# A change to a kernel

A Trainium2 kernel in Tile for eight cores. Each change is traced through the code before it is run; then its result is given, and at the end why.

## The inputs

From the reference program:

~~~python
kernel_name = 'mk_adaln_d2_jaxref_r8_20d611'
~~~

The reference program's inputs, by name, type and shape, before any split over the cores:

~~~text
L0_attn_x: bfloat16 [8, 256, 256]
L0_attn_Wq: bfloat16 [256, 256]
L0_attn_Wk: bfloat16 [256, 64]
L0_attn_Wv: bfloat16 [256, 64]
L0_attn_Wo: bfloat16 [256, 256]
L0_ffn_W1: bfloat16 [1024, 256]
L0_ffn_W2: bfloat16 [256, 1024]
L0_ffn_W3: bfloat16 [1024, 256]
L0_c: bfloat16 [8, 256]
L0_wmod: bfloat16 [256, 1536]
L1_attn_Wq: bfloat16 [256, 2048]
L1_attn_bq: bfloat16 [2048]
L1_attn_Wk: bfloat16 [256, 128]
L1_attn_bk: bfloat16 [128]
L1_attn_Wv: bfloat16 [256, 128]
L1_attn_bv: bfloat16 [128]
L1_attn_Wo: bfloat16 [2048, 256]
L1_attn_bo: bfloat16 [256]
L1_ffn_gate_w: bfloat16 [16, 256]
L1_ffn_w13: bfloat16 [16, 352, 256]
L1_ffn_w2: bfloat16 [16, 256, 176]
L1_ffn_sw13: bfloat16 [704, 256]
L1_ffn_sw2: bfloat16 [256, 352]
L1_c: bfloat16 [8, 256]
L1_wmod: bfloat16 [256, 1536]
~~~

## The kernel

This version passes the check below. Parts that the changes do not touch are left out, as marked.

~~~python
import contextlib
import numpy as np
import ml_dtypes
from concourse import mybir
import concourse.bass as bass
BF = mybir.dt.bfloat16
F32 = mybir.dt.float32
ALU = mybir.AluOpType
ACTF = mybir.ActivationFunctionType
AX = mybir.AxisListType
SOLO = False
FALLBACK = True
# ... lines 13 to 18 stand in the diff
    return {"L0_attn_x": (b, None, None), "L0_c": (b, None), "L1_c": (b, None)}
def _consts():
    p = np.arange(128)
    t = np.arange(256)
    theta = (1.0 / 10000.0 ** (np.arange(0, 8, 2, dtype=np.float32) / 8)).astype(np.float32)
    ang = t[None, :].astype(np.float32) * theta[p % 4][:, None]
    cs = np.concatenate([np.cos(ang), np.sin(ang)], axis=1).astype(np.float32)
    ident = np.eye(128)
    had = np.array([[(-1.0) ** bin(i & j).count("1") for j in range(128)] for i in range(128)])
    tri = np.where(t[None, :128] >= p[:, None], 0.0, -30000.0)
    hsel = (p[:, None] // 8 == np.arange(16)[None, :]).astype(np.float32)
    cb = np.concatenate([ident, had, tri, hsel, np.zeros((128, 112))], axis=1).astype(ml_dtypes.bfloat16)
    rep = np.zeros((64, 2, 4, 128), np.float32)
    for m in range(2):
        for j in range(4):
            for gg in range(4):
# ... lines 35 to 37 left out
def kernel(tc, ins, outs):
    nc = tc.nc
    V, S, G, T = nc.vector, nc.scalar, nc.gpsimd, nc.tensor
# ... lines 41 to 45 left out
    with contextlib.ExitStack() as es:
        es.enter_context(nc.allow_non_contiguous_dma(reason="small transposed vectors"))
        sb = es.enter_context(tc.sbuf_pool(name="sb", bufs=1))
        wk = es.enter_context(tc.sbuf_pool(name="wk", bufs=3))
        at = es.enter_context(tc.sbuf_pool(name="at", bufs=10))
        pp = es.enter_context(tc.psum_pool(name="pp", bufs=6))
        dr = es.enter_context(tc.tile_pool(name="dr", bufs=1, space=bass.MemoryType.DRAM))
        shared = {}
        def bank(dt=F32, name="bk"):
            if dt in shared:
                return shared[dt]
            return pp.tile([128, 512 if dt == F32 else 1024], dt, tag="b", name=name)
        def cbank(name):
            return pp.tile([128, 512], F32, tag="c", bufs=2, name=name)
# ... lines 60 to 64 left out
        wm = [sb.tile([128, 2, 1536], BF, name=f"wm{l}") for l in range(2)]
        wmd = [ins[f"L{l}_wmod"].rearrange("(k p) n -> p k n", p=128) for l in range(2)]
# ... lines 67 to 72 left out
        D = nc.sync.dma_start
        DT = nc.sync.dma_start_transpose
        D(out=x[:], in_=ins["L0_attn_x"][0].rearrange("(i p) d -> p i d", p=128))
        D(out=cT[:, 0, :], in_=ins["L0_c"].rearrange("o (k p) -> p (o k)", p=128))
        D(out=wkk[:], in_=ins["L0_attn_Wk"].rearrange("(k p) n -> p k n", p=128))
        D(out=wm[0][:, :, 0:512], in_=wmd[0][:, :, 0:512])
        D(out=wq[:], in_=ins["L0_attn_Wq"].rearrange("(k p) n -> p k n", p=128))
        D(out=cb[:], in_=cb_d[:, :])
        D(out=cs[:], in_=cs_d[:, :].rearrange("p (a t) -> p a t", a=2))
        D(out=rep[:], in_=rep_d[:, :].rearrange("p (a n) -> p a n", a=8))
        D(out=wv[:], in_=ins["L0_attn_Wv"].rearrange("(k p) n -> p k n", p=128))
        D(out=wm[0][:, :, 512:1536], in_=wmd[0][:, :, 512:1536])
        w2t = sb.tile([128, 8, 256], BF, name="w2t")
        DT(out=w2t[:], in_=ins["L0_ffn_W2"][:, :])
        ident, had, tri, hsel = cb[:, 0:128], cb[:, 128:256], cb[:, 256:384], cb[:, 384:400]
        wo0 = sb.tile([128, 2, 256], BF, name="wo0")
        D(out=wo0[:], in_=ins["L0_attn_Wo"].rearrange("(k p) n -> p k n", p=128))
# ... lines 90 to 100 stand in the diff
        D(out=wv1[:], in_=ins["L1_attn_Wv"].rearrange("(k p) n -> p k n", p=128))
        bcol = sb.tile([128, 2], BF, name="bcol")
        D(out=bcol[:, 0:1], in_=ins["L1_attn_bk"].rearrange("(p o) -> p o", o=1))
        D(out=bcol[:, 1:2], in_=ins["L1_attn_bv"].rearrange("(p o) -> p o", o=1))
        brow = sb.tile([1, 256], BF, name="brow")
        D(out=brow[:], in_=ins["L1_attn_bo"].rearrange("(o n) -> o n", o=1))
        w2n = sb.tile([128, 16, 2, 176], BF, name="w2n")
        D(out=w2n[:], in_=ins["L1_ffn_w2"].rearrange("e (p k) i -> p e (k i)", k=2).rearrange("p e (k i) -> p e k i", k=2))
# ... lines 109 to 111 left out
        for f in range(2):
            for s_ in range(2):
                D(out=w13d[f, s_], in_=w13s[f, s_])
        sw2n = sb.tile([128, 2, 384], BF, name="sw2n")
        D(out=sw2n[:, :, 0:352], in_=ins["L1_ffn_sw2"].rearrange("(p k) i -> p k i", k=2))
# ... lines 117 to 129 left out
        zt = sb.tile([128, 512], BF, name="zt")
        V.memset(zt[:], 0.0)
# ... lines 132 to 134 left out
        G.memset(vaug[:], 1.0)
        cw = sb.tile([128, 2, 128], BF, name="cw")
        G.memset(cw[:], 0.0)
        sx = sb.tile([128, 2, 18], F32, name="sx")
        G.memset(sx[:], 2.0)
        esel = sb.tile([128, 2, 128], BF, name="esel")
        G.memset(esel[:], 1.0)
        for f in range(2):
            ev = esel[:, f, :].rearrange("p (e i) -> p e i", i=16)
            G.affine_select(out=ev, in_=ev, pattern=[[1, 8], [0, 16]], compare_op=ALU.is_equal, fill=0.0, base=8 * f, channel_multiplier=-1)
# ... lines 145 to 151 stand in the diff
            S.activation(se[l][:], cT[:, l, :], ACTF.Exp, scale=-1.0)
        def silu_hi(l):
            V.tensor_scalar(se[l][:], se[l][:], 1.0, None, op0=ALU.add)
            V.reciprocal(se[l][:], se[l][:])
            V.tensor_tensor(scp[:, l, :, 0], cT[:, l, :], se[l][:], op=ALU.mult)
        def silu_lo(l):
            V.tensor_tensor(scf[l][:], cT[:, l, :], se[l][:], op=ALU.mult)
            V.tensor_tensor(scp[:, l, :, 1], scf[l][:], scp[:, l, :, 0], op=ALU.subtract)
        def mod_mm(l, halves, gates):
            ps = bank(name="mc")
            for half in halves:
                for a in range(2):
                    seg = (0, 1, 3, 4)[half * 2 + a]
                    for m in range(2):
                        c = half * 4 + a * 2 + m
                        for k in range(2):
                            T.matmul(ps[:, c:c + 1], wm[l][:, k, seg * 256 + m * 128:seg * 256 + m * 128 + 128], scp[:, l, k, 0:1], start=(k == 0), stop=(k == 1))
            if gates:
                for a in range(2):
                    for m in range(2):
                        for k in range(2):
                            o = (2, 5)[a] * 256 + m * 128
                            c = 8 + (a * 2 + m) * 2
                            T.matmul(ps[:, c:c + 2], wm[l][:, k, o:o + 128], scp[:, l, k, :], start=(k == 0), stop=(k == 1))
            return ps
        def mod_ev(l, halves, ps):
            for half in halves:
                V.tensor_copy(mcol[l][:, 2 * half, :], ps[:, 4 * half:4 * half + 2])
                V.tensor_scalar(mcol[l][:, 2 * half + 1, :], ps[:, 4 * half + 2:4 * half + 4], 1.0, None, op0=ALU.add)
        def gate_ev(l, ps):
            gl = sb.tile([128, 4], F32, name=f"gl{l}")
            g = sb.tile([128, 4], F32, name=f"g{l}")
            pv = ps[:, 8:16].rearrange("p (c h) -> p c h", h=2)
            ga = sb.tile([128, 4], F32, name=f"ga{l}")
            gg = sb.tile([128, 4], F32, name=f"gg{l}")
            gh = sb.tile([128, 2, 4], BF, name=f"gh{l}")
            V.tensor_copy(gl[:], pv[:, :, 1])
            V.tensor_tensor(g[:], pv[:, :, 0], gl[:], op=ALU.add)
            V.scalar_tensor_tensor(out=ga[:], in0=g[:], scalar=-1.0, in1=g[:], op0=ALU.mult, op1=ALU.max)
            V.tensor_scalar(gg[:], g[:], 0.0, 2.0, op0=ALU.is_ge, op1=ALU.mult)
            V.tensor_scalar(ga[:], ga[:], 0.25, None, op0=ALU.max)
            V.scalar_tensor_tensor(out=gg[:], in0=gg[:], scalar=1.0, in1=ga[:], op0=ALU.subtract, op1=ALU.mult)
            V.tensor_copy(gh[:, 0, :], gg[:])
            V.tensor_tensor(gh[:, 1, :], gg[:], gh[:, 0, :], op=ALU.subtract)
            return gh
        def gate_bc(gh):
            ps = bank(name="gbc")
            for c in range(4):
                for h in range(2):
                    T.matmul(ps[:, c * 128:(c + 1) * 128], gh[:, h, c:c + 1].to_broadcast([128, 128]), ident, start=(h == 0), stop=(h == 1))
            return ps
        class LN:
            def __init__(self, xt, l, half, name):
                self.xt, self.l, self.half = xt, l, half
                self.hT = sb.tile([128, 2, 256], BF, name=name)
# ... lines 207 to 210 left out
            def stat(self, *ii):
                sts = []
                for i in ii:
                    st = wk.tile([128, 6], F32, name="st")
                    V.bn_stats(st[:], self.xt[:, i, :])
                    sts.append(st)
                for i, st in zip(ii, sts):
                    V.bn_aggr(self.mv[i][:], st[:])
            def rstd(self, *ii):
                for i in ii:
                    S.activation(self.rs[i][:], self.mv[i][:, 1:2], ACTF.Ln, bias=epsc[:, 0:1])
                for i in ii:
                    S.activation(self.rs[i][:], self.rs[i][:], ACTF.Exp, scale=-0.5)
            def norm(self, i):
                V.tensor_scalar(self.xn[:, i, :], self.xt[:, i, :], self.mv[i][:, 0:1], self.rs[i][:, 0:1], op0=ALU.subtract, op1=ALU.mult)
            def trans(self, i, alloc=True):
                if alloc:
                    self.tp[i] = [bank(BF, name="lnt"), bank(BF, name="lnt")]
                for k in range(2):
                    T.transpose(self.tp[i][k][:, k * 128:(k + 1) * 128], self.xn[:, i, k * 128:(k + 1) * 128], ident)
# ... lines 231 to 238 left out
        ctxp = [cbank(name=f"ctx{i}") for i in range(2)]
        def zero(b):
            T.matmul(b[:], zt[:, 0:128], zt[:], start=True, stop=True, skip_group_check=True)
        def fill(n, w=224):
            for _ in range(n):
                T.matmul(ctxp[1][:, 288:288 + w], zt[:, 0:128], zt[:, 0:w], start=False, stop=True, skip_group_check=True)
# ... lines 245 to 268 left out
        mps = mod_mm(0, (0,), False)
# ... lines 270 to 277 left out
        hT = ln.hT
# ... lines 279 to 286 left out
        qr = sb.tile([128, 2, 256], BF, name="qr")
        qu = sb.tile([128, 2, 2, 256], BF, name="qu")
        kx = sb.tile([128, 2, 4, 256], BF, name="kx")
        def q_mm(m):
            ps = bank(name="qps")
            for a, w in enumerate((wq, wqr)):
                for k in range(2):
                    T.matmul(ps[:, a * 256:(a + 1) * 256], w[:, k, m * 128:(m + 1) * 128], hT[:, k, :], start=(k == 0), stop=(k == 1))
            return ps
        def q_rope(m, ps):
            V.tensor_tensor(qu[:, m], ps[:].rearrange("p (a t) -> p a t", a=2), cs[:], op=ALU.mult)
            V.tensor_tensor(qr[:, m, :], qu[:, m, 0, :], qu[:, m, 1, :], op=ALU.add)
        def kx_mm(m, jp):
            ps = bank(name="kxp")
            for jj in range(2):
                T.matmul(ps[:, jj * 256:(jj + 1) * 256], rep[:, m * 4 + jp * 2 + jj, :], kr[:], start=True, stop=True)
            return ps
        def kx_ev(m, jp, ps, act):
# ... lines 305 to 311 stand in the diff
                T.matmul(vps[:, i * 64:(i + 1) * 64], hT[:, k, i * 128:(i + 1) * 128], wv[:, k, :], start=(k == 0), stop=(k == 1))
# ... lines 313 to 318 stand in the diff
        def scores(b):
# ... lines 320 to 334 stand in the diff
            P = at.tile([128, 512], BF, name="P")
            S.activation(P[:], sbank[b][gg][:], ACTF.Exp, scale=isq)
            Pt[b, gg] = P
        def av(b):
            m, sub = batches[b]
            for gg in range(4):
                g, P = m * 4 + gg, Pt[b, gg]
                for jj in range(2 if sub < 2 else 4):
                    h = g * 4 + (2 * sub + jj if sub < 2 else jj)
                    o = slice(h * 9, h * 9 + 9)
                    if sub < 2:
                        T.matmul(ctxp[0][:, o], P[:, jj * 256:jj * 256 + 128], vaug[:, 0, g, :], start=False, stop=True, skip_group_check=True)
                        T.matmul(ctxp[1][:, o], P[:, jj * 256 + 128:jj * 256 + 256], vaug[:, 0, g, :], start=False, stop=True, skip_group_check=True)
                    else:
                        T.matmul(ctxp[1][:, o], P[:, jj * 128:jj * 128 + 128], vaug[:, 1, g, :], start=False, stop=True, skip_group_check=True)
        def wo_sum(h0, h1):
            for h in range(h0, h1):
# ... lines 352 to 361 stand in the diff
        G.tensor_scalar(hadn[:], had, -1.0, None, op0=ALU.mult)
        G.tensor_tensor(ksq[:], kr[:], kr[:], op=ALU.mult)
# ... lines 364 to 390 stand in the diff
            for f in range(2):
# ... lines 392 to 435 stand in the diff
        cn = sb.tile([128, 2, 256], BF, name="cn")
        ctxT = sb.tile([128, 2, 256], BF, name="ctxT")
        x1 = sb.tile([128, 2, 256], F32, name="x1")
        rdt = [sb.tile([128, 32], F32, name=f"rdt{i}") for i in range(2)]
        ln1 = LN(x1, 0, 1, "h1")
        def ctx_norm(i):
            cv = ctxp[i][:, 0:288].rearrange("p (h d) -> p h d", d=9)
            V.reciprocal(rdt[i][:], cv[:, :, 8])
            V.tensor_tensor(cn[:, i].rearrange("p (h d) -> p h d", d=8), cv[:, :, 0:8], rdt[i][:].unsqueeze(2).to_broadcast([128, 32, 8]), op=ALU.mult)
        def ctx_tr(i, act):
            tp = bank(BF, name="ctp")
            for k in range(2):
                T.transpose(tp[:, k * 128:(k + 1) * 128], cn[:, i, k * 128:(k + 1) * 128], ident)
            (S.copy if act else V.tensor_copy)(ctxT[:, :, i * 128:(i + 1) * 128], tp[:, 0:256].rearrange("p (k t) -> p k t", k=2))
        def ctx_wo(i):
            op = bank(name="op")
# ... lines 452 to 476 stand in the diff
            T.matmul(ps[:], had, cur[:, 2 * q:2 * q + 2, :], start=True, stop=False)
            T.matmul(ps[:], hadn[:] if sgn else had, cur[:, 4 + 2 * q:6 + 2 * q, :], start=False, stop=True)
            return ps
# ... lines 480 to 494 stand in the diff
            shared[F32], shared[BF] = bank(name="fb"), bank(BF, name="fbb")
            kf = sb.tile([128, 2, 256], BF, name="kf")
            for m in range(2):
                V.tensor_tensor(kf[:, m, :], kx[:, m, 0, :], kx[:, m, 1, :], op=ALU.add)
                V.tensor_tensor(kf[:, m, :], kf[:, m, :], kx[:, m, 2, :], op=ALU.add)
                V.tensor_tensor(kf[:, m, :], kf[:, m, :], kx[:, m, 3, :], op=ALU.add)
            vrep = sb.tile([128, 2, 256], BF, name="vrep")
            for i in range(2):
                V.tensor_copy(vrep[:, i, :].rearrange("p (g j d) -> p g j d", g=8, j=4), vaug[:, i, :, 0:8].unsqueeze(2).to_broadcast([128, 8, 4, 8]))
            hself = sb.tile([128, 16], F32, name="hself")
            V.tensor_copy(hself[:], hsel)
            with tc.For_i(0, 16, 1) as hh:
                for m in range(2):
                    qz = wk.tile([128, 256], BF, name="qz")
                    V.tensor_scalar(qz[:], qr[:, m, :], hself[:, bass.ds(hh, 1)], None, op0=ALU.mult)
                    for i in range(2):
# ... lines 511 to 514 left out
                        ss = wk.tile([128, 256], F32, name="ss")
                        V.tensor_copy(ss[:, 0:n], sp[:, 0:n])
                        G.affine_select(out=ss[:, 0:n], in_=ss[:, 0:n], pattern=[[-1, n]], compare_op=ALU.is_ge, fill=-3.0e38, base=128 * i, channel_multiplier=1)
                        mx = wk.tile([128, 4], F32, name="mx")
                        V.tensor_reduce(mx[:, 0:1], ss[:, 0:n], axis=AX.X, op=ALU.max)
                        V.tensor_scalar(mx[:, 1:2], mx[:, 0:1], -isq, None, op0=ALU.mult)
                        pe = wk.tile([128, 256], BF, name="pe")
                        S.activation(pe[:, 0:n], ss[:, 0:n], ACTF.Exp, scale=isq, bias=mx[:, 1:2], accum_out=mx[:, 2:3])
                        V.reciprocal(mx[:, 3:4], mx[:, 2:3])
                        tp = bank(BF, name="tp")
                        pt = wk.tile([128, 256], BF, name="pt")
                        cp = bank(name="cp")[:, 256:264]
                        for k in range(i + 1):
                            T.transpose(tp[:, k * 128:(k + 1) * 128], pe[:, k * 128:(k + 1) * 128], ident)
                        V.tensor_copy(pt[:, 0:n], tp[:, 0:n])
                        for k in range(i + 1):
                            T.matmul(cp, pt[:, k * 128:(k + 1) * 128], vrep[:, k, cols], start=(k == 0), stop=(k == i))
# ... lines 532 to 541 stand in the diff
            with tc.If(ok == 0):
                exact_attention()
        hT = ln1.hT
        a0 = sb.tile([128, 8, 256], BF, name="a0")
        def ffn_up(i, q):
            gp, up = bank(name="gp"), bank(name="up")
            for ps, w in ((gp, w1t), (up, w3t)):
                for mm in range(4):
                    m = 4 * q + mm
                    for k in range(2):
                        T.matmul(ps[:, mm * 128:(mm + 1) * 128], w[:, k, m * 128:(m + 1) * 128], hT[:, k, i * 128:(i + 1) * 128], start=(k == 0), stop=(k == 1))
            return gp, up
        def ffn_act(i, q, gu):
# ... lines 555 to 586 stand in the diff
            yp = cbank(name="yp")
            for k in range(8):
                T.matmul(yp[:, 0:256], a0[:, k, i * 128:(i + 1) * 128], w2h[:, k, :], start=(k == 0), stop=(k == 7))
            V.tensor_tensor(x2[:, i, :], yp[:, 0:256], x1[:, i, :], op=ALU.add)
            ln2.stat(i)
            ln2.rstd(i)
# ... lines 593 to 601 stand in the diff
        for i in range(2):
            ln2.evac(i, 0, True)
            ln2.evac(i, 1, False)
        hT = ln2.hT
        kT = sb.tile([128, 256], BF, name="kT")
        vT = sb.tile([128, 256], BF, name="vT")
        kvp = [bank(name="kvp") for _ in range(2)]
        for a, w in enumerate((wv1, wk1)):
            for k in range(2):
# ... lines 611 to 616 stand in the diff
        vwp = bank(name="vwp")
        for k in range(2):
# ... lines 619 to 624 stand in the diff
        rd1 = sb.tile([128, 2], F32, name="rd1")
        P1 = sb.tile([128, 2, 256], BF, name="P1")
        PT = sb.tile([128, 2, 2, 128], BF, name="PT")
        x3 = sb.tile([128, 2, 256], F32, name="x3")
        ln3 = LN(x3, 1, 1, "h3")
        for i in range(2):
            V.tensor_reduce(nm[:, i:i + 1], sp1[i][:, 0:256], axis=AX.X, op=ALU.max, negate=True)
            S.activation(P1[:, i, :], sp1[i][:, 0:256], ACTF.Exp, bias=nm[:, i:i + 1], accum_out=den1[:, i:i + 1])
        S.copy(vw[:].rearrange("p i d -> p (i d)"), vwp[:])
        for i in range(2):
            tp = bank(BF, name="p1t")
            for k in range(2):
# ... lines 637 to 642 stand in the diff
                T.matmul(ap[:, 0:256], PT[:, i, k, :], vw[:, k, :], start=(k == 0), stop=(k == 1))
# ... lines 644 to 652 stand in the diff
        A = sb.tile([128, 26, 256], BF, name="A", tag="big0")
        G.memset(A[96:128, 2, :], 0.0)
        hT = ln3.hT
        lg = bank(name="lg")
        for i in range(2):
            for k in range(2):
                T.matmul(lg[:, i * 16:(i + 1) * 16], hT[:, k, i * 128:(i + 1) * 128], gwt[:, k, :], start=(k == 0), stop=(k == 1))
# ... lines 660 to 662 left out
        V.tensor_reduce(gm[:], lgv, axis=AX.X, op=ALU.max, negate=True)
        for i in range(2):
            S.activation(sx[:, i, 0:16], lgv[:, i, :], ACTF.Exp, bias=gm[:, i:i + 1], accum_out=gsum[:, i:i + 1])
        S.preload_act_table_set("silu_and_others")
# ... lines 667 to 671 left out
        units = [([wsh(0), wsh(1)], None), ([wsh(2)], None)]
        for f in range(2):
            for j in range(0, 10, 2):
                units.append(([wex(f, j), wex(f, j + 1)], f))
# ... lines 676 to 682 stand in the diff
                        T.matmul(ps[0:t[1], a * 256:(a + 1) * 256], t[w][:, k], hT[:, k, :], start=(k == 0), stop=(k == 1))
            return gb_, ub_
        def unit_act(u, gu):
            tl, f = units[u]
            n, w = tl[0][1], 256 * len(tl)
            sg = wk.tile([128, 512], BF, name="sg2")
            S.activation(sg[0:n, 0:w], gu[0][0:n, 0:w], ACTF.Silu)
            d = tl[1][0] - tl[0][0] if len(tl) > 1 else 1
            dst = A[0:n, tl[0][0]:tl[0][0] + d + 1:d, :] if len(tl) > 1 else A[0:n, tl[0][0]:tl[0][0] + 1, :]
# ... lines 692 to 705 stand in the diff
                T.matmul(yps[i][:, 0:256], A[:, idx, i * 128:(i + 1) * 128], w, start=(cnt[i] == 0), stop=(cnt[i] == 24))
                cnt[i] += 1
        NU = len(units)
        gus = [unit_mm(0), unit_mm(1)]
# ... lines 710 to 716 left out
        V.tensor_tensor(rp[:, :, 0:16], sx[:, :, 0:16], rp[:, :, 0:16], op=ALU.subtract)
        V.tensor_reduce(ws[:], rp[:, :, 0:16], axis=AX.X, op=ALU.add)
        V.scalar_tensor_tensor(out=ws[:], in0=gsum[:], scalar=1e-20, in1=ws[:], op0=ALU.mult, op1=ALU.add)
        V.reciprocal(ws[:], ws[:])
        V.tensor_tensor(cw[:, :, 0:16], rp[:, :, 0:16], ws[:].unsqueeze(2).to_broadcast([128, 2, 16]), op=ALU.mult)
        ctp2 = bank(BF, name="ctp2")
        for i in range(2):
            T.transpose(ctp2[:, i * 128:(i + 1) * 128], cw[:, i, :], ident)
        cTT = sb.tile([128, 256], BF, name="cTT")
        V.tensor_copy(cTT[:], ctp2[:, 0:256])
        unit_act(0, gus[0])
        gus.append(unit_mm(2))
        Cp = bank(name="Cp")
        for f in range(2):
# ... lines 731 to 742 stand in the diff
            y_mm(1, u)
        for u in range(NU - 2, NU):
            y_mm(0, u)
        for u in range(2, NU):
            y_mm(1, u)
        obs = [sb.tile([128, 256], BF, name=f"ob{i}") for i in range(2)]
        for i in range(2):
            yt = wk.tile([128, 256], F32, name="yt")
            V.tensor_tensor(yt[:].rearrange("q (p k) -> q k p", k=2), yps[i][:, 0:256].rearrange("q (k p) -> q k p", k=2), gbr[1].rearrange("q (p k) -> q k p", k=2), op=ALU.mult)
            V.tensor_tensor(obs[i][:], yt[:], x3[:, i, :], op=ALU.add)
        ms.__exit__(None, None, None)
        if SOLO:
            for i in range(2):
                nc.gpsimd.dma_start(out=outs[0][0, i * 128:(i + 1) * 128, :], in_=obs[i][:])
            for r, tt in enumerate((x1, x2, x3)):
                nc.gpsimd.dma_start(out=outs[0][r+1].rearrange("(i p) d -> p i d", p=128), in_=tt[:])
            nc.gpsimd.dma_start(out=outs[0][4].rearrange("(i p) d -> p i d", p=128)[:, :, 0:128], in_=cw[:])
            nc.gpsimd.dma_start(out=outs[0][5].rearrange("(i p) d -> p i d", p=128), in_=hT[:])
        else:
            for i in range(2):
                every = sb.tile([128, 8, 256], BF, name=f"every{i}", tag=("big2", "fw1")[i])
                with tc.collective(replica_groups=[list(range(8))], shared_outs=[every[:]], sems=1) as cc:
                    (recv,) = cc.sems
                    cc.remote_dma_broadcast_einops(every[:], obs[i][:], remote_sem=recv, repeat="R p f -> S p R f")
                    cc.wait_inc(recv, 16, acquire=[every[:]])
                nc.sync.dma_start(out=outs[0].rearrange("r (i p) d -> i p r d", p=128)[i], in_=every[:])
~~~

## The check

Each version is built for the chip and then run in the instruction-level simulator with its race detector on. The run must end, and the outputs must be finite and agree with the reference within bounds. A version can fail by a data race, a semaphore race, a deadlock, NaN or inf, wrong values, a read of memory that it has not written, or a refusal by the build. The simulator fills memory that was never written with NaN and refuses most reads of bytes that still belong to an earlier tile. Tile gives a tile its slot at its first write; tiles of one tag take their slots in the order in which the code first writes them, while other ready work may be reordered; a deadlock over slots is found when the kernel is built.

## Change 1, to the kernel above

~~~diff
--- before.py
+++ after.py
@@ -13,6 +13,7 @@
 SAFE_BOUND = 2.0 * np.sqrt(8.0) * 60.0
 EPS = 1e-5
 WARM = 12
+POOL_UNITS = (3, 6, 8)
 OK_ENGINES = mybir.ALL_ENGINES
 def input_shard_spec():
     b = ("core_a", "core_b", "hbm")
@@ -90,11 +91,11 @@
         D(out=cT[:, 1, :], in_=ins["L1_c"].rearrange("o (k p) -> p (o k)", p=128))
         wo1 = sb.tile([128, 16, 256], BF, name="wo1", tag="big2")
         D(out=wo1[:], in_=ins["L1_attn_Wo"].rearrange("(h p) n -> p h n", p=128))
+        D(out=wm[1][:], in_=wmd[1])
         w1t = sb.tile([128, 2, 1024], BF, name="w1t")
         DT(out=w1t[:], in_=ins["L0_ffn_W1"][:, :])
         w3t = sb.tile([128, 2, 1024], BF, name="w3t")
         DT(out=w3t[:], in_=ins["L0_ffn_W3"][:, :])
-        D(out=wm[1][:], in_=wmd[1])
         wk1 = sb.tile([128, 2, 128], BF, name="wk1")
         wv1 = sb.tile([128, 2, 128], BF, name="wv1")
         D(out=wk1[:], in_=ins["L1_attn_Wk"].rearrange("(k p) n -> p k n", p=128))
@@ -145,7 +146,7 @@
         G.memset(sw2n[:, :, 352:384], 0.0)
         scp = sb.tile([128, 2, 2, 2], BF, name="scp")
         mcol = [sb.tile([128, 4, 2], F32, name=f"mcol{l}") for l in range(2)]
-        gbr = [sb.tile([128, 256], F32, name="gbr0"), None]
+        gbr = [None, None]
         scf = [sb.tile([128, 2], F32, name=f"scf{l}") for l in range(2)]
         se = [sb.tile([128, 2], F32, name=f"se{l}") for l in range(2)]
         def silu_exp(l):
@@ -305,7 +306,6 @@
             o = kx[:, m, 2 * jp:2 * jp + 2, :].rearrange("p j t -> p (j t)")
             (S.copy if act else V.tensor_copy)(o, ps[:])
         qp = q_mm(0)
-        silu_lo(0)
         vps = bank(name="vps")
         for i in range(2):
             for k in range(2):
@@ -313,6 +313,11 @@
         kp = kx_mm(0, 0)
         kx_ev(0, 0, kp, True)
         q_rope(0, qp)
+        kp = kx_mm(0, 1)
+        kx_ev(0, 1, kp, False)
+        qp = q_mm(1)
+        q_rope(1, qp)
+        silu_lo(0)
         S.copy(vaug[:, :, :, 0:8], vps[:, 0:128].rearrange("p (i g d) -> p i g d", i=2, g=8))
         batches = [(0, 0), (0, 1), (1, 0), (1, 1), (0, 2), (1, 2)]
         sbank, Pt = {}, {}
@@ -320,15 +325,17 @@
             m, sub = batches[b]
             sps = [bank(name="sp") for _ in range(4)]
             nj = 2 if sub < 2 else 4
-            for gg in range(4):
-                T.matmul(sps[gg][:].rearrange("p (j t) -> p j t", j=nj)[:, :, 0:128], ident, tri.unsqueeze(1).to_broadcast([128, nj, 128]), start=True, stop=False, skip_group_check=True)
-            for jj in range(2 if sub < 2 else 4):
-                for gg in range(4):
-                    r = slice(32 * gg, 32 * gg + 32)
-                    if sub < 2:
-                        T.matmul(sps[gg][:, jj * 256:(jj + 1) * 256], kx[r, m, 2 * sub + jj, 0:128], qr[r, m, :], start=False, stop=True, skip_group_check=True)
-                    else:
-                        T.matmul(sps[gg][:, jj * 128:(jj + 1) * 128], kx[r, m, jj, 128:256], qr[r, m, 128:256], start=False, stop=True, skip_group_check=True)
+            for half in range(2):
+                gs = (2 * half, 2 * half + 1)
+                for gg in gs:
+                    T.matmul(sps[gg][:].rearrange("p (j t) -> p j t", j=nj)[:, :, 0:128], ident, tri.unsqueeze(1).to_broadcast([128, nj, 128]), start=True, stop=False, skip_group_check=True)
+                for jj in range(nj):
+                    for gg in gs:
+                        r = slice(32 * gg, 32 * gg + 32)
+                        if sub < 2:
+                            T.matmul(sps[gg][:, jj * 256:(jj + 1) * 256], kx[r, m, 2 * sub + jj, 0:128], qr[r, m, :], start=False, stop=True, skip_group_check=True)
+                        else:
+                            T.matmul(sps[gg][:, jj * 128:(jj + 1) * 128], kx[r, m, jj, 128:256], qr[r, m, 128:256], start=False, stop=True, skip_group_check=True)
             sbank[b] = sps
         def soft(b, gg):
             m, sub = batches[b]
@@ -352,10 +359,9 @@
                 for i in range(2):
                     T.matmul(ctxp[i][:, 384:512], ident, wo1[:, h, i * 128:(i + 1) * 128], start=False, stop=True, skip_group_check=True)
         scores(0)
-        kp = kx_mm(0, 1)
-        kx_ev(0, 1, kp, False)
-        qp = q_mm(1)
-        q_rope(1, qp)
+        for m in range(2):
+            kp = kx_mm(1, m)
+            kx_ev(1, m, kp, False)
         qsq = sb.tile([128, 2, 256], BF, name="qsq")
         ksq = sb.tile([64, 256], BF, name="ksq")
         hadn = sb.tile([128, 128], BF, name="hadn")
@@ -364,27 +370,56 @@
         G.tensor_tensor(qsq[:], qr[:], qr[:], op=ALU.mult)
         for gg in range(4):
             soft(0, gg)
-        kp = kx_mm(1, 0)
-        kx_ev(1, 0, kp, False)
         scores(1)
+        fill(4)
         mps = mod_mm(0, (1,), True)
+        mod_ev(0, (1,), mps)
+        gh = gate_ev(0, mps)
         av(0)
-        kp = kx_mm(1, 1)
-        kx_ev(1, 1, kp, False)
         for gg in range(4):
             soft(1, gg)
-        mod_ev(0, (1,), mps)
-        gh = gate_ev(0, mps)
         scores(2)
+        wo_sum(0, 4)
+        av(1)
         gbc = gate_bc(gh)
-        wo_sum(0, 6)
-        av(1)
         wo0g = sb.tile([128, 2, 256], BF, name="wo0g")
-        V.tensor_copy(gbr[0][:], gbc[:, 256:512])
+        gbb = sb.tile([128, 256], BF, name="gbb")
+        V.tensor_copy(gbb[:], gbc[:, 256:512])
         V.tensor_tensor(wo0g[:], wo0[:], gbc[:, 0:256].unsqueeze(1).to_broadcast([128, 2, 256]), op=ALU.mult)
+        silu_exp(1)
+        for gg in range(4):
+            soft(2, gg)
+        silu_hi(1)
+        silu_lo(1)
         w2g = sb.tile([128, 8, 256], BF, name="w2g", tag="big1")
-        V.tensor_tensor(w2g[:], w2t[:], gbr[0][:].unsqueeze(1).to_broadcast([128, 8, 256]), op=ALU.mult)
+        V.tensor_tensor(w2g[:], w2t[:], gbb[:].unsqueeze(1).to_broadcast([128, 8, 256]), op=ALU.mult)
         cur = w2g
+        nmx = sb.tile([128, 2], F32, name="nmx")
+        nmb = sb.tile([128, 2], BF, name="nmb")
+        scores(3)
+        nps = bank(name="nps")
+        for m in range(2):
+            for i in range(2):
+                c = (m * 2 + i) * 16
+                T.matmul(nps[:, c:c + 16], qsq[:, m, i * 128:(i + 1) * 128], hsel, start=True, stop=True)
+        for i in range(2):
+            T.matmul(nps[:, 64 + i * 8:72 + i * 8], ksq[:, i * 128:(i + 1) * 128], hsel[0:64, 0:8], start=True, stop=True)
+        wo_sum(4, 7)
+        av(2)
+        fill(1)
+        V.tensor_reduce(nmx[:, 0:1], nps[:, 0:64], axis=AX.X, op=ALU.max)
+        V.tensor_reduce(nmx[:, 1:2], nps[:, 64:80], axis=AX.X, op=ALU.max)
+        V.tensor_copy(nmb[:], nmx[:])
+        def fwht(s, E):
+            nxt = sb.tile([128, 8, 256], BF, name=f"fw{s}", tag=("big0", "fw1")[s])
+            d = 1 << s
+            cv = cur[:].rearrange("p (a two b) n -> p a two b n", two=2, b=d)
+            nv = nxt[:].rearrange("p (a two b) n -> p a two b n", two=2, b=d)
+            E.tensor_tensor(nv[:, :, 0], cv[:, :, 0], cv[:, :, 1], op=ALU.add)
+            E.tensor_tensor(nv[:, :, 1], cv[:, :, 0], cv[:, :, 1], op=ALU.subtract)
+            return nxt
+        cur = fwht(0, V)
+        cur = fwht(1, V)
         for k in range(2):
             src = w2n[:, :, k, :].rearrange("p (f e) (j i) -> p f j e i", f=2, i=16)
             dst = w2p[:, k].rearrange("p (f j) (e i) -> p f j e i", f=2, i=16)
@@ -392,44 +427,13 @@
                 G.tensor_copy(dst[:, f], src[:, f])
             DT(out=w2tt[:, k], in_=w2p[:, k].rearrange("p t c -> p (t c)"))
             DT(out=sw2t[:, k], in_=sw2n[:, k])
-        silu_exp(1)
-        for gg in range(4):
-            soft(2, gg)
-        silu_hi(1)
-        silu_lo(1)
-        nps = bank(name="nps")
-        for m in range(2):
-            for i in range(2):
-                c = (m * 2 + i) * 16
-                T.matmul(nps[:, c:c + 16], qsq[:, m, i * 128:(i + 1) * 128], hsel, start=True, stop=True)
-        for i in range(2):
-            T.matmul(nps[:, 64 + i * 8:72 + i * 8], ksq[:, i * 128:(i + 1) * 128], hsel[0:64, 0:8], start=True, stop=True)
-        nmx = sb.tile([128, 2], F32, name="nmx")
-        nmb = sb.tile([128, 2], BF, name="nmb")
-        V.tensor_reduce(nmx[:, 0:1], nps[:, 0:64], axis=AX.X, op=ALU.max)
-        V.tensor_reduce(nmx[:, 1:2], nps[:, 64:80], axis=AX.X, op=ALU.max)
-        V.tensor_copy(nmb[:], nmx[:])
-        scores(3)
-        wo_sum(6, 12)
-        av(2)
-        for s in range(2):
-            nxt = sb.tile([128, 8, 256], F32 if s < 1 else BF, name=f"fw{s}", tag=("big0", "fw1")[s])
-            d = 1 << s
-            cv = cur[:].rearrange("p (a two b) n -> p a two b n", two=2, b=d)
-            nv = nxt[:].rearrange("p (a two b) n -> p a two b n", two=2, b=d)
-            V.tensor_tensor(nv[:, :, 0], cv[:, :, 0], cv[:, :, 1], op=ALU.add)
-            V.tensor_tensor(nv[:, :, 1], cv[:, :, 0], cv[:, :, 1], op=ALU.subtract)
-            cur = nxt
         for gg in range(4):
             soft(3, gg)
-        nrow = bank(name="nrow")
-        for c in range(2):
-            T.matmul(nrow[0:1, c * 128:(c + 1) * 128], nmb[:, c:c + 1], ident, start=True, stop=True)
-        nr2 = sb.tile([1, 2], F32, name="nr2")
-        V.tensor_reduce(nr2[:], nrow[0:1, 0:256].rearrange("p (c t) -> p c t", c=2), axis=AX.X, op=ALU.max)
         scores(4)
-        wo_sum(12, 16)
         mps = mod_mm(1, (0, 1), True)
+        mraw = sb.tile([128, 16], F32, name="mraw")
+        V.tensor_copy(mraw[:], mps[:, 0:16])
+        wo_sum(7, 9)
         av(3)
         okf = sb.tile([1, 1], F32, name="okf")
         oki = sb.tile([1, 1], mybir.dt.int32, name="oki")
@@ -452,25 +456,25 @@
             for k in range(2):
                 T.matmul(op[:, 0:256], ctxT[:, k, i * 128:(i + 1) * 128], wo0g[:, k, :], start=(k == 0), stop=(k == 1))
             V.tensor_tensor(x1[:, i, :], op[:, 0:256], x[:, i, :], op=ALU.add)
-        V.tensor_tensor(okf[:], nr2[:, 0:1], nr2[:, 1:2], op=ALU.add)
-        V.tensor_scalar(oki[:], okf[:], SAFE_BOUND, None, op0=ALU.is_le)
         ctx_norm(0)
+        nr2 = sb.tile([1, 2], F32, name="nr2")
         for gg in range(4):
             soft(4, gg)
-        mod_ev(1, (0, 1), mps)
-        gh = gate_ev(1, mps)
         scores(5)
+        nrow = bank(name="nrow")
+        for c in range(2):
+            T.matmul(nrow[0:1, c * 128:(c + 1) * 128], nmb[:, c:c + 1], ident, start=True, stop=True)
+        wo_sum(9, 12)
         ctx_tr(0, False)
-        gbc = gate_bc(gh)
         gar = sb.tile([128, 512], F32, name="gar")
         gbr[1] = gar[:, 256:512]
         wo1g = sb.tile([128, 256], BF, name="wo1g")
         bog = sb.tile([1, 256], BF, name="bog")
+        V.tensor_reduce(nr2[:], nrow[0:1, 0:256].rearrange("p (c t) -> p c t", c=2), axis=AX.X, op=ALU.max)
+        V.tensor_tensor(okf[:], nr2[:, 0:1], nr2[:, 1:2], op=ALU.add)
+        V.tensor_scalar(oki[:], okf[:], SAFE_BOUND, None, op0=ALU.is_le)
         av(4)
         ctx_wo(0)
-        ln1.stat(0)
-        V.tensor_copy(gar[:], gbc[:])
-        G.tensor_tensor(bog[:], brow[:], gar[0:1, 0:256], op=ALU.mult)
         w2h = sb.tile([128, 8, 256], BF, name="w2h")
         def had_mm(q, sgn):
             ps = bank(name="hp")
@@ -480,15 +484,12 @@
         def had_ev(q, sgn, ps):
             o = 2 * q + 4 * sgn
             S.activation(w2h[:, o:o + 2, :].rearrange("p a n -> p (a n)"), ps[:], ACTF.Copy, scale=1.0 / 32.0)
-        h00 = had_mm(0, 0)
         for gg in range(4):
             soft(5, gg)
-        ln1.rstd(0)
         av(5)
+        ctx_norm(1)
+        h00 = had_mm(0, 0)
         h01 = had_mm(0, 1)
-        ctx_norm(1)
-        ln1.norm(0)
-        ln1.trans(0)
         had_ev(0, 0, h00)
         had_ev(0, 1, h01)
         def exact_attention():
@@ -532,10 +533,6 @@
                         V.tensor_scalar(cn[:, i, cols], cp, mx[:, 3:4], None, op0=ALU.mult)
             ctx_tr(0, True)
             ctx_wo(0)
-            ln1.stat(0)
-            ln1.rstd(0)
-            ln1.norm(0)
-            ln1.trans(0, False)
             shared.clear()
         if FALLBACK:
             ok = nc.values_load(oki[0:1, 0:1], min_val=0, max_val=1, skip_runtime_bounds_check_because="is_le yields 0 or 1", engines=OK_ENGINES)
@@ -555,32 +552,39 @@
             sg = wk.tile([128, 512], BF, name="sg")
             S.activation(sg[:], gu[0][:], ACTF.Silu)
             V.tensor_tensor(a0[:, 4 * q:4 * q + 4, i * 128:(i + 1) * 128], sg[:].rearrange("p (a t) -> p a t", a=4), gu[1][:].rearrange("p (a t) -> p a t", a=4), op=ALU.mult)
-        ctx_tr(1, True)
+        ctx_tr(1, False)
+        ln1.stat(0)
+        ln1.rstd(0)
+        ctx_wo(1)
+        h10 = had_mm(1, 0)
+        had_ev(1, 0, h10)
+        ln1.norm(0)
+        ln1.trans(0)
+        ln1.stat(1)
+        ln1.rstd(1)
         ln1.evac(0, 0, False)
         ln1.evac(0, 1, False)
-        ctx_wo(1)
-        for i in range(2):
-            V.tensor_tensor(wo1g[:, i * 128:(i + 1) * 128], ctxp[i][:, 384:512], gar[:, i * 128:(i + 1) * 128], op=ALU.mult)
-        h10 = had_mm(1, 0)
-        had_ev(1, 0, h10)
+        S.preload_act_table_set("silu_and_others")
+        h11 = had_mm(1, 1)
         gu00 = ffn_up(0, 0)
-        ln1.stat(1)
-        ln1.rstd(1)
-        S.preload_act_table_set("silu_and_others")
         ln1.norm(1)
+        ln1.trans(1)
         gu01 = ffn_up(0, 1)
-        ln1.trans(1)
         ln1.evac(1, 0, False)
         ln1.evac(1, 1, False)
+        had_ev(1, 1, h11)
         ffn_act(0, 0, gu00)
         ffn_act(0, 1, gu01)
         gu10 = ffn_up(1, 0)
         ffn_act(1, 0, gu10)
         gu11 = ffn_up(1, 1)
-        h11 = had_mm(1, 1)
-        had_ev(1, 1, h11)
         ffn_act(1, 1, gu11)
         S.preload_act_table_set("natural_log_exp_and_others")
+        mod_ev(1, (0, 1), mraw)
+        gh = gate_ev(1, mraw)
+        gbc = gate_bc(gh)
+        S.copy(gar[:], gbc[:])
+        G.tensor_tensor(bog[:], brow[:], gar[0:1, 0:256], op=ALU.mult)
         x2 = sb.tile([128, 2, 256], F32, name="x2")
         ln2 = LN(x2, 1, 0, "h2")
         def ffn_down(i):
@@ -593,9 +597,17 @@
         ffn_down(0)
         ffn_down(1)
         ln2.norm(0)
+        for i in range(2):
+            V.tensor_tensor(wo1g[:, i * 128:(i + 1) * 128], ctxp[i][:, 384:512], gar[:, i * 128:(i + 1) * 128], op=ALU.mult)
         ln2.norm(1)
+        lfb = cbank(name="lfb")
+        def fillL(n, w=224):
+            for _ in range(n):
+                T.matmul(lfb[:, 0:w], zt[:, 0:128], zt[:, 0:w], start=True, stop=True, skip_group_check=True)
+        fillL(6)
         ln2.trans(0)
         ln2.trans(1)
+        fillL(4)
         bcf = sb.tile([128, 2], F32, name="bcf")
         V.tensor_scalar(bcf[:, 0:1], bcol[:, 0:1], 1.0 / 128.0, None, op0=ALU.mult)
         V.tensor_copy(bcf[:, 1:2], bcol[:, 1:2])
@@ -611,6 +623,7 @@
                 T.matmul(kvp[a][:, 0:256], w[:, k, :], hT[:, k, :], start=(k == 0), stop=(k == 1))
         V.tensor_scalar(vT[:], kvp[0][:, 0:256], bcf[:, 1:2], None, op0=ALU.add)
         S.activation(kT[:], kvp[1][:, 0:256], ACTF.Identity, scale=1.0 / 128.0, bias=bcf[:, 0:1])
+        fillL(4)
         sp1 = [bank(name="sp1") for _ in range(2)]
         for i in range(2):
             T.matmul(sp1[i][:, 0:256], vT[:, i * 128:(i + 1) * 128], kT[:], start=True, stop=True)
@@ -619,6 +632,7 @@
             o = vwp[:, k * 256:(k + 1) * 256]
             T.matmul(o, vT[:, k * 128:(k + 1) * 128], wo1g[:], start=True, stop=False)
             T.matmul(o, orow[:], bog[:], start=False, stop=True)
+        fillL(6)
         vw = sb.tile([128, 2, 256], BF, name="vw")
         nm = sb.tile([128, 2], F32, name="nm")
         den1 = sb.tile([128, 2], F32, name="den1")
@@ -637,6 +651,7 @@
                 T.transpose(tp[:, k * 128:(k + 1) * 128], P1[:, i, k * 128:(k + 1) * 128], ident)
             V.tensor_copy(PT[:, i], tp[:, 0:256].rearrange("p (k t) -> p k t", k=2))
             V.reciprocal(rd1[:, i:i + 1], den1[:, i:i + 1])
+        fillL(2)
         for i in range(2):
             ap = bank(name="ap")
             for k in range(2):
@@ -644,9 +659,11 @@
             V.scalar_tensor_tensor(out=x3[:, i, :], in0=ap[:, 0:256], scalar=rd1[:, i:i + 1], in1=x2[:, i, :], op0=ALU.mult, op1=ALU.add)
         ln3.stat(0, 1)
         ln3.rstd(0, 1)
+        fillL(12)
         for i in range(2):
             ln3.norm(i)
             ln3.trans(i)
+            fillL(2)
         for i in range(2):
             ln3.evac(i, 0, True)
             ln3.evac(i, 1, False)
@@ -676,7 +693,7 @@
         units.insert(len(units), ([wex(0, 10), wex(1, 10)], 2))
         C = sb.tile([128, 2, 256], BF, name="C")
         def unit_mm(u):
-            gb_, ub_ = bank(name="mg"), bank(name="mu")
+            gb_, ub_ = (cbank("mg"), cbank("mu")) if u == 2 else (bank(name="mg"), bank(name="mu"))
             for ps, w in ((gb_, 2), (ub_, 3)):
                 for a, t in enumerate(units[u][0]):
                     for k in range(2):
@@ -692,14 +709,19 @@
             na = len(tl)
             if f is None:
                 V.tensor_tensor(dst, sg[0:n, 0:w].rearrange("p (a t) -> p a t", a=na), gu[1][0:n, 0:w].rearrange("p (a t) -> p a t", a=na), op=ALU.mult)
-            else:
-                su = wk.tile([128, 512], BF, name="su")
-                V.tensor_tensor(su[:], sg[:], gu[1][:], op=ALU.mult)
-                cc_ = C[:] if f == 2 else C[:, f:f + 1, :].to_broadcast([128, 2, 256])
-                V.tensor_tensor(dst, su[:].rearrange("p (a t) -> p a t", a=na), cc_, op=ALU.mult)
-        yps = [cbank(name=f"y{i}") for i in range(2)]
+                return None
+            su = wk.tile([128, 512], BF, name="su")
+            V.tensor_tensor(su[:], sg[:], gu[1][:], op=ALU.mult)
+            cc_ = C[:] if f == 2 else C[:, f:f + 1, :].to_broadcast([128, 2, 256])
+            def fin():
+                E = G if u in POOL_UNITS else V
+                E.tensor_tensor(dst, su[:].rearrange("p (a t) -> p a t", a=na), cc_, op=ALU.mult)
+            return fin
+        yps = []
         cnt = [0, 0]
         def y_mm(i, u):
+            while len(yps) <= i:
+                yps.append(cbank(name="y"))
             for t in units[u][0]:
                 idx = t[0]
                 w = sw2t[:, :, idx, :] if idx < 3 else w2tt[:, :, idx - 3, :]
@@ -731,12 +753,15 @@
             T.matmul(Cp[:, f * 256:(f + 1) * 256], esel[:, f, :], cTT[:], start=True, stop=True)
         unit_act(1, gus[1])
         S.copy(C[:].rearrange("p f t -> p (f t)"), Cp[:])
-        unit_act(2, gus[2])
+        fin = unit_act(2, gus[2])
         for u in range(3, NU):
             gu = unit_mm(u)
-            unit_act(u, gu)
+            fin2 = unit_act(u, gu)
+            fin()
+            fin = fin2
             if u >= 5:
                 y_mm(0, u - 5)
+        fin()
         for u in range(NU - 5, NU - 2):
             y_mm(0, u)
         for u in range(0, 2):
~~~

### Trace

1. The hunks, in order.
- `POOL_UNITS = (3, 6, 8)` is new. The `wm[1]` load moves ahead of two transposing loads on the same queue.
- `gbr` loses its first tile. `silu_lo(0)`, `kx_mm(0, 1)` and `q_mm(1)` move (PSUM tag "b", 6 slots).
- `scores` writes its four banks in two halves.
- `kx_mm(1, m)`, gate 0, `silu_*(1)`, the norm test and the w2p copies are reordered; `gbb` is BF16; `fw0` becomes BF16 (tag "big0"); `mraw` copies `mps`; the `wo_sum` ranges change (`ctxp[i][:, 384:512]`).
- `ln1.*(0)` moves behind the `If`, and leaves `exact_attention`.
- The FFN order changes; gate 1 and `wo1g` come later.
- `lfb` and `fillL` are new (tag "c", 2 slots).
- Unit 2 takes two "c" banks; `fin` delays the second product; `yps` is made lazily.

2. Early part. `silu_lo(0)` writes `scp[:, 0, :, 1]`. Does anything read it before? `mod_mm(0, (0,), False)` takes only `scp[:, l, k, 0:1]`; the gate call that reads both columns, `mod_mm(0, (1,), True)`, follows `scores(1)`. Closed. Banks in first-write order are qps, vps, kxp, kxp, qps: five, and each has an evacuation that depends only on its own bank.

3. `scores`, b=0: nj=2. Half 0 writes the mask into sps[0] and sps[1] with `start=True`, then for jj=0,1 adds kx·qr with `start=False`; half 1 does the same for sps[2] and sps[3]. Each bank still gets its mask before its products, and the PSUM page of the Trainium skill makes the `first_mm` clear per bank and quadrant, so halves do not disturb each other. For b=4, nj=4 and four 128-column pieces fill the 512 columns. `scores(2)` is (1, 0) and reads kx[:, 1, 0:2] and qr[:, 1], both written before. Closed.

4. Hadamard and gate. `gbb` is written by `V.tensor_copy(gbb[:], gbc[:, 256:512])` before the w2g product. `fwht(0, V)` reads `cur` = w2g and returns fw0; `fwht(1, V)` reads fw0 through the rebound `cur`. fw0 shrinks from 8192 to 4096 bytes per partition, while A, of the same tag, needs 26·256·2 = 13312. Two extra BF16 roundings cost about 2^-9 relative each, alongside operands already rounded to BF16. No clear failure.

5. `mraw`: `mod_mm(1, (0, 1), True)` fills columns 0 to 7 and 8 to 15, so `mps[:, 0:16]` holds all that `mod_ev` and `gate_ev` read. `scp[:, 1]` comes from `silu_hi(1)` and `silu_lo(1)`, called earlier. `mcol[1]` and `gar` are written before the `ln2.evac` calls, `wo1g` and `bog`. Closed.

6. `wo_sum(h0, h1)` adds `wo1[:, h, ...]` into `ctxp[i][:, 384:512]` for h in `range(h0, h1)`; wo1 is `[128, 16, 256]`. Do the new ranges cover 16 heads?
- Before: `wo_sum(0, 6)`, `wo_sum(6, 12)`, `wo_sum(12, 16)`: 6+6+4 = 16.
- After: `wo_sum(0, 4)`, `wo_sum(4, 7)`, `wo_sum(7, 9)`, `wo_sum(9, 12)`: 4+3+2+3 = 12.
The line `wo_sum(12, 16)` is removed and none with 12 to 16 is added. Could a left-out line hold it? The left-out lines are unchanged, and the old printed calls already made exactly 16, so another call would have counted heads twice. Those between the definition and the read of `ctxp[i][:, 384:512]` are only four inside the `For_i` of `exact_attention`. Heads 12, 13, 14 and 15 are never added.

7. Effect. `wo1g` multiplies this sum by the gate row; `vwp` is vT·wo1g plus the bias row; `x3` adds the normalised P1·vw to x2, and x3 feeds ln3, the router and the output. A quarter of the head terms is missing from the projection: about half its size if the heads' weights are independent, a quarter if alike. `gate_ev` holds the gate's magnitude at 0.25 or more, so the gate does not hide it. The values stay finite, as the columns were already accumulated over heads 0 to 11.

8. Tag "c": the order of first writes is ctxp0, ctxp1, yp, yp, lfb, mg, mu, y, y. The first yp needs ctxp's slot, yet `wo1g`, which reads ctxp, is now written after both `ffn_down` calls. Is that a cycle? `wo1g` needs only ctxp and `gar`; `gar` needs `gbc`, from tag "b", and `mraw`. None of these needs yp. The scheduler may therefore take this ready VectorE work ahead of the x2 additions that wait for yp. No cycle.

9. The rest of tag "c". `lfb` waits for the first yp, which its x2 addition frees; it is written with `start=True` and never read. Unit 2's pair waits for the second yp and for the last `fillL(2)`, both earlier. The y tiles wait for unit 2's Silu and its product, called before the loop's first `y_mm` at u=5. Closed.

10. `fin`: each call closes over its own `u`, `dst` and `su`. At u=3, fin of unit 2 runs after unit 3's product; at u=7, `y_mm(0, 2)` reads what that wrote; at u=12, `y_mm(0, 7)` reads unit 7, finished at u=8. The final `fin()` covers unit 12 before any read of it. Two `su` tiles live at once fit 3 slots. GpSimd for units 3, 6 and 8 touches A, su and C, all in SBUF, so the rule that it cannot access PSUM holds.

11. The fallback: x1[:, 0] is rewritten by `ctx_wo(0)` inside the `If`, and `ln1.stat(0)` now runs after it for either branch, so the removed lines there are replaced. `nr2`, `okf` and `oki` are written before `values_load`. For tag "b" around the FFN, h11 waits only for its own `had_ev`, while the two lnt banks are freed by `evac`. Closed.

12. Weighing. The slot order of step 8 is the only place near a deadlock, and ready-work reordering resolves it. The missing heads of step 6 hold on every schedule, with no error raised by build or race detector. The forecast is a finished run with finite outputs that disagree with the reference; the remaining doubt is whether the check's bounds are wide enough to absorb four missing heads.

Verdict before the run: it gives wrong values (chance of passing: 7 in 100).

### Result

The version deadlocked.

~~~text
concourse.bass_interp.DeadlockException: Deadlock detected!
Tile yp_1038 (needed by I-1039, InstMatmult from kernel.py::593) is waiting for a slot of tag 'c' of pool 'pp' (bufs=2); all of that tag's slots are held by ctx0_195, ctx1_196.
If the tiles on a line above must be live at the same time, raise bufs= for their tag or give some of them another tag.
Core 0, ins I-1040, InstMatmult from kernel.py::593 deadlocked waiting for instruction I-1039, InstMatmult from kernel.py::593 to start in instruction I-1040
Core 0, ins I-1041, InstMatmult from kernel.py::593 deadlocked waiting for instruction I-1040, InstMatmult from kernel.py::593 to start in instruction I-1041
Core 0, ins I-1047, InstTensorTensor from kernel.py::594 deadlocked waiting for instruction I-1046, InstMatmult from kernel.py::593 to complete in instruction I-1047
Core 0, ins I-1049, InstBNStats from kernel.py::216 deadlocked waiting for instruction I-1047, InstTensorTensor from kernel.py::594 to complete in instruction I-1049
Core 0, ins I-1050, InstBNStatsAggregate from kernel.py::219 deadlocked waiting for instruction I-1049, InstBNSt
~~~

## Why change 1 failed

Another version passed the same check. Against the failing version (the hunks that bear on the fault; 5 others are left out):

~~~diff
--- before.py
+++ after.py
@@ -464,7 +481,7 @@
         nrow = bank(name="nrow")
         for c in range(2):
             T.matmul(nrow[0:1, c * 128:(c + 1) * 128], nmb[:, c:c + 1], ident, start=True, stop=True)
-        wo_sum(9, 12)
+        wo_sum(9, 16)
         ctx_tr(0, False)
         gar = sb.tile([128, 512], F32, name="gar")
         gbr[1] = gar[:, 256:512]
@@ -568,6 +585,9 @@
         h11 = had_mm(1, 1)
         gu00 = ffn_up(0, 0)
         ln1.norm(1)
+        wos = sb.tile([128, 256], F32, name="wos")
+        for i in range(2):
+            V.tensor_copy(wos[:, i * 128:(i + 1) * 128], ctxp[i][:, 384:512])
         ln1.trans(1)
         gu01 = ffn_up(0, 1)
         ln1.evac(1, 0, False)
@@ -596,9 +611,11 @@
             ln2.rstd(i)
         ffn_down(0)
         ffn_down(1)
+        gbc = gate_bc(gh)
+        S.copy(gar[:], gbc[:])
+        G.tensor_tensor(bog[:], brow[:], gar[0:1, 0:256], op=ALU.mult)
         ln2.norm(0)
-        for i in range(2):
-            V.tensor_tensor(wo1g[:, i * 128:(i + 1) * 128], ctxp[i][:, 384:512], gar[:, i * 128:(i + 1) * 128], op=ALU.mult)
+        V.tensor_tensor(wo1g[:], wos[:], gar[:, 0:256], op=ALU.mult)
         ln2.norm(1)
         lfb = cbank(name="lfb")
         def fillL(n, w=224):
~~~

`cbank` gives tag "c" two slots, and `ctxp` takes both for ctx0 and ctx1. The last reads of those tiles, `ctxp[i][:, 384:512]` in the `wo1g` products, now stand after `ffn_down(0)` and `ffn_down(1)`.

The first `ffn_down` starts with `yp = cbank(name="yp")`. Its first matmul, I-1039, needs a slot, and the message names ctx0_195 and ctx1_196 as the holders. The other matmuls, I-1040 to I-1046, stand behind it; the x2 addition I-1047 waits for I-1046, and the statistics I-1049 wait for I-1047. The `wo1g` products follow this work on VectorE. Likely they are held behind it in order, since the printed message breaks off before naming them. So yp waits for ctx to be freed, and ctx for reads queued behind yp's consumer.

The rule, from the code and the message: a slot's last reader must be able to run before the tile that needs the slot.

The repair copies the columns into SBUF with `V.tensor_copy(wos[...], ctxp[i][:, 384:512])` ahead of `ffn_down`, and `wo1g` then reads `wos`. That cures the cycle. Before the change, the `wo1g` products stood before `ffn_down`, which protected them.

On a chip. The build stops while the instructions are being ordered, so no program exists and nothing reaches a chip.

The trace in hindsight. Step 8 went wrong. It asked the right question, then closed it with "The scheduler may therefore take this ready VectorE work ahead of the x2 additions". It read "may be reordered" as covering this work, without checking whether the order on VectorE was fixed. The independence of `wo1g` from yp was correct but insufficient. With two slots, both held by ctx, both last reads written after `yp = cbank(name="yp")` and its VectorE consumer, and the engines kept in the written order by `tc.manual_schedule()`, the cycle was visible in program order. Step 12 repeated the error with "ready-work reordering resolves it", and so forecast a finished run with wrong values instead of a deadlock.

Step 6 holds: 4+3+2+3 = 12 of 16 heads. That is a real second fault, hidden because the build stopped first; its wrong values were not run. The passing version lacks it, since `wo_sum(9, 16)` makes 4+3+2+7 = 16. The slot order in steps 8 and 9 otherwise recounts correctly.

To carry over. When a change moves the last read of a tile past the first write of a later tile with the same fully occupied tag, check the engine order of that read against the new tile's consumers. Where the order on that engine is fixed, as under `tc.manual_schedule()`, do not count on reordering to break the cycle.
